# A change to a kernel

A Trainium2 kernel in raw Bass. Each change is traced through the code before it is run; then its result is given, and at the end why.

## The inputs

From the reference program:

~~~python
kernel_name = 'mk_adaln_attn_ffn_d2_seqx_r4_6bc801'
~~~

The reference program's inputs, by name, type and shape:

~~~text
x: float32 [2, 1024, 256]
itok_B_0_6: int32 [2]
itok_B_0_7: int32 [2]
itok_Sx32_0_1023: int32 [1024, 32]
condB_uprev: float32 [2]
itok_B_0_8: int32 [2]
mask_SxS_bk0: bool [1024, 1024]
mask_Sx32_bk1: bool [1024, 32]
L0_cond_down_w: float32 [8, 256, 128]
L0_cond_down_b: float32 [8, 128]
L0_cond_up_w: float32 [8, 128, 256]
L0_cond_up_b: float32 [8, 256]
L0_cond_ln_g: float32 [8, 256]
L0_cond_ln_b: float32 [8, 256]
L0_attn_key: float32 [4, 256, 256]
L0_attn_value: float32 [4, 256, 256]
L0_attn_time_maa_x: float32 [256]
L0_attn_time_maa_w: float32 [256]
L0_attn_time_maa_k: float32 [256]
L0_attn_time_maa_v: float32 [256]
L0_attn_time_maa_r: float32 [256]
L0_attn_time_maa_w1: float32 [256, 128]
L0_attn_time_maa_w2: float32 [4, 32, 256]
L0_attn_time_decay: float32 [256]
L0_attn_time_decay_w1: float32 [256, 64]
L0_attn_time_decay_w2: float32 [64, 256]
L0_attn_time_faaaa: float32 [4, 64]
L0_attn_W_r: float32 [256, 256]
L0_attn_W_k: float32 [256, 256]
L0_attn_W_v: float32 [256, 256]
L0_attn_W_o: float32 [256, 256]
L0_attn_ln_w: float32 [256]
L0_attn_ln_b: float32 [256]
L0_cond2_W1: float32 [256, 1024]
L0_cond2_b1: float32 [1024]
L0_cond2_W2: float32 [1024, 192]
L0_cond2_b2: float32 [192]
L0_cond2_We: float32 [8, 1024, 64]
L0_cond2_be: float32 [8, 64]
L0_ffn_Wg: float32 [256, 8]
L0_ffn_W1: float32 [8, 256, 1024]
L0_ffn_b1: float32 [8, 1024]
L0_ffn_W2: float32 [8, 1024, 256]
L0_ffn_b2: float32 [8, 256]
L1_cond_Wq: float32 [256, 256]
L1_cond_bq: float32 [256]
L1_cond_Wk: float32 [256, 256]
L1_cond_bk: float32 [256]
L1_cond_Wv: float32 [256, 256]
L1_cond_bv: float32 [256]
L1_cond_Wo: float32 [256, 256]
L1_cond_bo: float32 [256]
L1_attn_Wq: float32 [256, 16, 64]
L1_attn_Wk: float32 [256, 16, 64]
L1_attn_Wv: float32 [256, 16, 64]
L1_attn_Wo: float32 [16, 64, 256]
L1_cond2_W1: float32 [10, 256, 64]
L1_cond2_b1: float32 [10, 64]
L1_cond2_W2: float32 [10, 64, 256]
L1_cond2_b2: float32 [10, 256]
L1_cond2_gamma: float32 [10, 256]
L1_cond2_beta: float32 [10, 256]
L1_ffn_W_r: float32 [256, 256]
L1_ffn_W_k: float32 [256, 256]
L1_ffn_W_v: float32 [256, 256]
L1_ffn_mu_r: float32 [256]
L1_ffn_mu_k: float32 [256]
~~~

## The kernel

This version passes the check below. Parts that the changes do not touch are left out, as marked.

~~~python
from contextlib import ExitStack
import numpy as np
import concourse.bass as bass
from concourse import mybir
F32 = mybir.dt.float32
BF16 = mybir.dt.bfloat16
I32 = mybir.dt.int32
U32 = mybir.dt.uint32
U8 = mybir.dt.uint8
ALU = mybir.AluOpType
ACT = mybir.ActivationFunctionType
AX = mybir.AxisListType
P = 128
B = 2
S = 1024
D = 256
N = B * S
NT = N // P
TB_ = S // P
E = 8
FH = 1024
CAP = 512
ENG = ("pe", "act", "dve", "pool", "sp")
class Prog:
    def __init__(self, nc, ctx):
        self.nc, self.ctx = nc, ctx
        self.q = {e: [] for e in ENG}
        self.n = {}
        self.seen = {e: {} for e in ENG}
        self.sem = {}
        self.k = 0
        self.bar = []
        self.phase("p0")
    def new_sem(self, name):
        self.k += 1
        s = self.ctx.enter_context(self.nc.semaphore(f"{name}_{self.k}"))
        self.n[s] = 0
        return s
    def phase(self, name):
        for e in ("pe", "act", "dve", "pool"):
            self.sem[e] = self.new_sem(f"{name}_{e}")
    def wait(self, e, *hs):
        for h in hs:
            if h is None:
                continue
            if isinstance(h, list):
                self.wait(e, *h)
                continue
            s, v = h
            if self.seen[e].get(s, 0) < v:
                self.seen[e][s] = v
                self.q[e].append(lambda eng, s=s, v=v: eng.wait_ge(s, v))
    def op(self, e, fn, *waits, inc=True):
        self.wait(e, *waits)
        if not inc:
            self.q[e].append(lambda eng: fn(eng))
            return None
        s = self.sem[e]
        self.n[s] += 1
        self.q[e].append(lambda eng, s=s: fn(eng).then_inc(s, 1))
        return (s, self.n[s])
    def dma(self, e, sem, fn, *waits):
        self.wait(e, *waits)
        self.n[sem] += 16
        self.q[e].append(lambda eng, s=sem: fn(eng).then_inc(s, 16))
        return (sem, self.n[sem])
    def barrier(self, name):
        last = [(self.sem[e], self.n[self.sem[e]]) for e in ("pe", "act", "dve", "pool")]
        last = [h for h in last if h[1]]
        self.bar = last
        for e in ("pe", "act", "dve", "pool"):
            self.wait(e, *last)
        self.phase(name)
        return last
class Arena:
    def __init__(self, t, size):
        self.t, self.size, self.lo, self.hi = t, size, 0, size
    def up(self, n, dt=F32):
        a, self.lo = self.lo, self.lo + n
        assert self.lo <= self.hi, (self.lo, self.hi)
        v = self.t[:, a:a + n]
        return v if dt == F32 else v.bitcast(dt)
    def down(self, n):
        self.hi -= n
        assert self.lo <= self.hi, (self.lo, self.hi)
        return self.t[:, self.hi:self.hi + n]
CV = ["maa_x", "maa_w", "maa_k", "maa_v", "maa_r", "decay", "faaaa", "ln_w", "ln_b", "bq", "bk", "mu_r", "mu_k", "bo"]
CIDX = {n: 2 * i for i, n in enumerate(CV)}
CB1 = 2 * len(CV)
NCV = CB1 + 8 + 64
def build(nc, a, out, dbg=None):
    with ExitStack() as ctx:
        pr = Prog(nc, ctx)
        op, dma = pr.op, pr.dma
        WORDS = 52600
        arena = Arena(ctx.enter_context(nc.sbuf_tensor("arena", [P, WORDS], F32)), WORDS)
        PS = ctx.enter_context(nc.psum_tensor("PS", [P, 8, 512], F32))
        bank_free = [[] for _ in range(8)]
        bank_at = [0]
        def bank():
            i = bank_at[0]
            bank_at[0] = (i + 1) % 8
            return i, bank_free[i]
        def mm(out_, lhsT, rhs, start, stop, waits=(), inc=None):
            return op("pe", lambda e: e.matmul(out_, lhsT, rhs, start=start, stop=stop), *waits,
                      inc=stop if inc is None else inc)
        ident = arena.up(P)
# ... lines 108 to 111 left out
        X = arena.up(NT * D).rearrange("p (t c) -> p t c", t=NT)
# ... lines 113 to 117 left out
        def cv(name, c):
            i = CIDX[name] + c
            return cvec[:, i:i + 1]
# ... lines 121 to 127 left out
        def load_id(i, n):
            def f(e):
                regs[i] = e.value_load(ids[0:1, i:i + 1], min_val=0, max_val=n - 1)
            pr.wait("sp", h_ids)
            pr.q["sp"].append(f)
        def load(sem, dst, src, *waits):
            return dma("sp", sem, lambda e: e.dma_start(dst, src), *waits)
        def load_by(sem, dst, src_of, i, *waits):
            return dma("sp", sem, lambda e: e.dma_start(dst, src_of(regs[i])), *waits)
        def kmaj(name, c=2):
            return a[name].rearrange("(c p) n -> p c n", c=c)
        base0 = arena.lo
        Xg = nc.dram_tensor("xg", (2 * E * CAP, D), F32, kind="Internal").ap()
        Ye = nc.dram_tensor("ye", (E * CAP, D), F32, kind="Internal").ap()
        s_x = pr.new_sem("s_x")
        def adapter(tag, bi, K, n_ids, idx0, down, down_b, up, up_b, gb, srcT, dstT, waits, wb):
            sem = pr.new_sem("s_ad")
            wd, wu, small, bub, zT, xb, y, st = wb
            load_id(idx0 + bi, n_ids)
            load_by(sem, wd, lambda r: a[down].rearrange("e (c p) k -> e p c k", c=2)[bass.ds(r, 1)].rearrange("e p c k -> (e p) c k"), idx0 + bi, *waits)
            load_by(sem, wu[0:K], lambda r: a[up][bass.ds(r, 1)].rearrange("e k h -> (e k) h"), idx0 + bi)
            load_by(sem, small, lambda r: a[gb][bass.ds(r, 1)].rearrange("e p c -> (e p) c"), idx0 + bi)
            h_w = load_by(sem, bub, lambda r: a[up_b][bass.ds(r, 1)].rearrange("e h -> (e h)").partition_broadcast(P), idx0 + bi)
            xs = X[:, TB_ * bi:TB_ * bi + TB_, :]
            h_xb = op("pool", lambda e: e.tensor_tensor(xb, xs, bub.unsqueeze(1).broadcast_to([P, TB_, D]), ALU.add), h_w, *waits)
            hz = []
            yield
            for n in range(2):
                i, fr = bank()
                for c in range(2):
                    h = mm(PS[0:K, i, :], wd[:, c, :], srcT[:, c, 512 * n:512 * n + 512], c == 0, c == 1, [h_w, fr, waits])
                h = op("act", lambda e, i=i, n=n: e.activation(zT[0:K, 512 * n:512 * n + 512], PS[0:K, i, :], ACT.Relu, bias=small[0:K, 4:5]), h)
                bank_free[i] = [h]
# ... lines 161 to 195 left out
        def in_turns(gens):
            out_ = [None] * len(gens)
            live = list(range(len(gens)))
            while live:
                for g in list(live):
                    v = next(gens[g], "end")
                    if v == "end":
                        live.remove(g)
                    else:
                        out_[g] = v
            return out_
        def adapter_space(K):
            return (arena.up(2 * K).rearrange("p (c k) -> p c k", c=2), arena.up(D), arena.up(8)[:, 0:5], arena.up(D),
                    arena.up(S), arena.up(TB_ * D).rearrange("p (t c) -> p t c", t=TB_),
                    arena.up(TB_ * D).rearrange("p (t c) -> p t c", t=TB_), arena.up(96))
        def to_T(src, dst, waits, eng="act"):
            last = []
            for g in range(2):
                for c in range(2):
                    i, fr = bank()
                    for j in range(4):
                        t = 4 * g + j
                        h = op("pe", lambda e, i=i, j=j, t=t, c=c: e.transpose(PS[:, i, P * j:P * j + P], src[:, t, P * c:P * c + P], ident), fr, waits, inc=(j == 3))
                    if eng == "act":
                        h = op("act", lambda e, i=i, c=c, g=g: e.copy(dst[:, c, 512 * g:512 * g + 512], PS[:, i, :]), h)
# ... lines 221 to 225 left out
        def finish():
            last = [(pr.sem[e], pr.n[pr.sem[e]]) for e in ("pe", "act", "dve", "pool") if pr.n[pr.sem[e]]] or pr.bar
            s_o = pr.new_sem("s_o")
            for b in range(B):
                h = dma("sp", s_o, lambda e, b=b: e.dma_start(out.rearrange("(t p) c -> p t c", p=P)[:, TB_ * b:TB_ * b + TB_, :], X[:, TB_ * b:TB_ * b + TB_, :]), last)
            pr.wait("sp", h)
            with nc.Block() as block:
                for name, eng in (("sync", "sp"), ("tensor", "pe"), ("scalar", "act"), ("vector", "dve"), ("gpsimd", "pool")):
                    def run(e, items=pr.q[eng]):
                        for it in items:
                            it(e)
                    {"sync": block.sync, "tensor": block.tensor, "scalar": block.scalar, "vector": block.vector, "gpsimd": block.gpsimd}[name](run)
# ... lines 238 to 264 left out
        for b in range(B):
            load_id(2 + b, E)
            load(s_wc, Wc[b][:, :, 0:192], a["L0_cond2_W2"].rearrange("(f p) n -> p f n", f=8))
            load_by(s_wc, Wc[b][:, :, 192:256], lambda r: a["L0_cond2_We"].rearrange("e (f p) n -> e p f n", f=8)[bass.ds(r, 1)].rearrange("e p f n -> (e p) f n"), 2 + b)
            load(s_wc, bc[b][:, 0:192], a["L0_cond2_b2"].partition_broadcast(P))
            load_by(s_wc, bc[b][:, 192:256], lambda r: a["L0_cond2_be"][bass.ds(r, 1)].rearrange("e n -> (e n)").partition_broadcast(P), 2 + b)
        h_wc = load(s_wc, Wg, kmaj("L0_ffn_Wg"))
        pr.barrier("b")
        arena.lo = mark2
        def full():
            return arena.up(2 * S).rearrange("p (c s) -> p c s", c=2)
# ... lines 276 to 284 left out
        KR, RR = full(), full()
        rp = full()
        Wb = arena.up(P)
        PB = arena.up(P)
        TD = arena.up(16).rearrange("p (c n) -> p c n", c=2)
        KD = [arena.up(S) for _ in range(2)]
        ATb = arena.up(14 * P)
        def flat(z):
            return z.rearrange("p c s -> p (c s)")
        RP2 = [flat(z).rearrange("p (n a h l) -> p n a h l", n=8, a=8, h=2) for z in (kT, wT)]
        AS = flat(tmp)[:, 0:14 * P].rearrange("p (q m k) -> p q m k", q=7, m=2)
        TT = [z.rearrange("p (q m n h l) -> p q m n h l", q=7, m=2, n=4, h=2) for z in (ATb, flat(rT)[:, 0:14 * P])]
        SD = [flat(xx)[:, S * j:S * j + S].rearrange("p (n j) -> p n j", n=8) for j in range(2)]
# ... lines 298 to 303 left out
        for b in range(B):
# ... lines 305 to 322 left out
            for q, (f, nm) in enumerate(((0, "w"), (1, "k"), (2, "v"), (3, "r"))):
# ... lines 324 to 357 left out
                dT = {"k": kT, "v": vT, "r": rT}[nm]
                hh = []
                for c in range(2):
                    for n in range(2):
# ... lines 362 to 366 left out
                        bank_free[i] = [h]
                        hh.append(h)
                if nm == "v":
                    for t in range(0, TB_, 2):
# ... lines 371 to 375 left out
                        bank_free[i] = [h]
                        hh.append(h)
                rd[q % 2] = [hh]
                ek[nm] = hh
            hk, hv, hr = ek["k"], ek["v"], ek["r"]
            w4, r4, k4, v4 = (z.rearrange("p c (m l) -> p (c m) l", l=16) for z in (wT, rT, kT, vT))
# ... lines 382 to 400 left out
            rp5 = rp.rearrange("p c (n a l) -> p c n a l", n=8, a=8)
            def spread(c, eng, waits):
                h = op(eng, lambda e: e.memset(RP2[c], 0.0), waits)
                hs_ = []
                for hh_ in range(2):
                    rows = slice(64 * hh_, 64 * hh_ + 64)
                    hs_.append(op("act", lambda e, rows=rows, hh_=hh_: e.copy(RP2[c][rows, :, :, hh_, :], rp5[rows, c]), h, hrp))
                return hs_
            G4, y4 = (z.rearrange("p c (m l) -> p (c m) l", l=16) for z in (Gb, yl))
            rg4 = [z.rearrange("p c (m l) -> p (c m) l", l=16) for z in (rg, kT)]
# ... lines 411 to 414 left out
            for dl in range(17):
                L = 16 - dl
                if dl < 16:
                    dst = rg4[dl % 2]
                    if dl:
                        hrg = [op(eng, lambda e, ms=ms, dl=dl, L=L, dst=dst: e.tensor_tensor(dst[:, ms, 0:L], r4[:, ms, dl:16], G4[:, ms, 0:L], ALU.mult), hG, rg_rd[dl % 2])
                               for eng, ms in (("pool", slice(96, 128)), ("dve", slice(0, 96)))]
                        if dl < 15:
                            hG = op("dve", lambda e, dl=dl, L=L: e.tensor_tensor(G4[:, :, 0:L - 1], G4[:, :, 0:L - 1], w4[:, :, dl:15], ALU.mult), hrg, hw)
# ... lines 424 to 456 left out
            def rounds(c):
# ... lines 458 to 460 left out
                def turn(q0):
# ... lines 462 to 464 left out
                    for q in range(q0, q0 + nq):
                        for m in range(2):
                            o = 256 * (q - q0) + P * m
                            h = op("pe", lambda e, q=q, m=m, o=o: e.transpose(PS[:, i, o:o + P], AS[:, q - 1, m, :], ident), fr, ha[q], inc=(q == q0 + nq - 1 and m == 1))
                    as_new.append(h)
                    o = TT[c][:, q0 - 1:q0 - 1 + nq].rearrange("p q m n h l -> p (q m n h l)")
# ... lines 471 to 505 left out
            def states(c):
                i, fr = bank()
                for n in range(8):
                    for hh_ in range(2):
                        ch = P * c + 64 * hh_
                        h = mm(PS[64 * hh_:64 * hh_ + 64, i, 64 * n:64 * n + 64], KEs[c][:, P * n + 64 * hh_:P * n + 64 * hh_ + 64], vtok[:, n, ch:ch + 64], True, True, [fr, hKE[c], hv], inc=(n == 7 and hh_ == 1))
                hs = op("dve", lambda e: e.memset(St[:, c, 0, :], 0.0), hprev)
                for n in range(7):
# ... lines 514 to 519 left out
            def outputs(c):
                for g in range(2):
                    i, fr = bank()
                    for j in range(4):
# ... lines 524 to 526 left out
                        for hh_ in range(2):
                            r_, ch = 64 * hh_, P * c + 64 * hh_
                            h = mm(PS[r_:r_ + 64, i, o + 16:o + P].rearrange("p (q l) -> p q l", l=16), vtok[:, n, ch:ch + 64], TT[c][:, :, n // 4, n % 4, hh_, :], False, True, inc=(j == 3 and hh_ == 1))
                    ys = yl[:, c, 512 * g:512 * g + 512]
                    h = op("dve", lambda e, i=i, ys=ys: e.tensor_tensor(ys, ys, PS[:, i, :], ALU.add), h, hyl)
# ... lines 532 to 549 left out
            for g in range(32):
                h = op("dve", lambda e, g=g: e.bn_aggr(mv[:, g, :], st[:, 6 * g:6 * g + 6]), h if g == 0 else None)
            h = op("dve", lambda e: e.tensor_scalar(st[:, 256:288], mv[:, :, 1], 0.00064, None, ALU.add), h)
            h = op("act", lambda e: e.activation(st[:, 288:320], st[:, 256:288], ACT.Sqrt), h)
            h = op("dve", lambda e: e.reciprocal(st[:, 320:352], st[:, 288:320]), h)
            h = op("dve", lambda e: e.tensor_tensor(yg, yg, mv[:, :, 0:1].broadcast_to([P, 32, 64]), ALU.subtract), h)
            h = op("dve", lambda e: e.tensor_tensor(yg, yg, st[:, 320:352].unsqueeze(2).broadcast_to([P, 32, 64]), ALU.mult), h)
            hyn = h
            hT_n = []
            for c in range(2):
                for g in range(2):
                    i, fr = bank()
                    for j in range(4):
                        t = 4 * g + j
                        h = op("pe", lambda e, i=i, j=j, t=t, c=c: e.transpose(PS[:, i, P * j:P * j + P], ytok[:, t, P * c:P * c + P], ident), fr, hyn, inc=(j == 3))
                    h = op("act", lambda e, i=i, c=c, g=g: e.activation(tmp[:, c, 512 * g:512 * g + 512], PS[:, i, :], ACT.Identity, bias=cv("ln_b", c), scale=cv("ln_w", c)), h, as_rd)
                    bank_free[i] = [h]
                    hT_n.append(h)
            for t in range(0, TB_, 2):
                i, fr = bank()
                for j in range(2):
                    for k in range(2):
                        h = mm(PS[:, i, D * j:D * j + D], tmp[:, k, P * (t + j):P * (t + j) + P], Wo[:, k, :], k == 0, k == 1, [fr, hT_n])
                xs = X[:, TB_ * b + t:TB_ * b + t + 2, :]
                h = op("dve", lambda e, i=i, xs=xs: e.tensor_tensor(xs, xs, PS[:, i, :].rearrange("p (a c) -> p a c", a=2), ALU.add), h)
                bank_free[i] = [h]
            hprev = [(pr.sem[e], pr.n[pr.sem[e]]) for e in ("pe", "act", "dve", "pool")]
        bar = pr.barrier("c")
        if dbg == "x0":
            return finish()
        arena.lo = base0
        CN = arena.up(4 * S).bitcast(BF16).rearrange("p (t k) -> p t k", t=TB_)
        PM = arena.up(2 * S).bitcast(U8).rearrange("p (t k) -> p t k", t=TB_)
        e_mark = arena.lo
        C1 = arena.up(NT * D).rearrange("p (t c) -> p t c", t=NT)
        c_mark = arena.lo
        b2e = arena.up(E * D)
        s_b2 = pr.new_sem("s_b2")
        h_wc = [h_wc, load(s_b2, b2e, a["L0_ffn_b2"].rearrange("e c -> (e c)").partition_broadcast(P), bar)]
        NEX = 2
        exw = [(arena.up(2 * FH).rearrange("p (c n) -> p c n", c=2), arena.up(8 * D).rearrange("p (f n) -> p f n", f=8)) for _ in range(NEX)]
        h_ex = {}
        s_ex = [pr.new_sem("s_ex") for _ in range(NEX)]
        def get_w(e_, waits=()):
            load(s_ex[e_ % NEX], exw[e_ % NEX][0], a["L0_ffn_W1"][e_].rearrange("(c p) n -> p c n", c=2), *waits)
            h_ex[e_] = load(s_ex[e_ % NEX], exw[e_ % NEX][1], a["L0_ffn_W2"][e_].rearrange("(f p) n -> p f n", f=8))
        for e_ in range(NEX):
            get_w(e_, [bar])
        zt = arena.up(2048)
        iota = arena.up(S)
        pki = arena.up(TB_ * 32).bitcast(I32).rearrange("p (t j) -> p t j", t=TB_)
        pkf = arena.up(TB_ * 32).rearrange("p (t j) -> p t j", t=TB_)
        pkm = arena.up(TB_ * 8).bitcast(U8).rearrange("p (t j) -> p t j", t=TB_)
        hit = arena.up(S // 2).bitcast(BF16)
        pkmf = arena.up(TB_ * 32).rearrange("p (t j) -> p t j", t=TB_)
        s_pk = pr.new_sem("s_pk")
        load(s_pk, iota, a["k_iota"])
        load(s_pk, pki, a["idx"].rearrange("(t p) j -> p t j", p=P))
        load(s_pk, pkm, a["imask"].rearrange("(t p) j -> p t j", p=P))
        h_pk = load(s_pk, PM, a["pmask"].rearrange("(t p) k -> p t k", p=P))
        h = op("pool", lambda e: e.tensor_copy(pkf, pki), h_pk)
        h = op("pool", lambda e: e.tensor_scalar(pkf, pkf, 1.0, None, ALU.add), h)
        h2 = op("pool", lambda e: e.tensor_copy(pkmf, pkm), h_pk)
        h = op("pool", lambda e: e.tensor_tensor(pkf, pkf, pkmf, ALU.mult), h, h2)
        h = op("pool", lambda e: e.tensor_scalar(pkf, pkf, 1.0, None, ALU.subtract), h)
        h_pkf = h
        def count(eng, t, j, h):
            col = pkf[:, t, j:j + 1]
            if j == 0:
                return op(eng, lambda e: e.tensor_scalar(CN[:, t, :], iota, col, None, ALU.is_equal), h_pkf)
            if eng == "dve":
                return op(eng, lambda e: e.scalar_tensor_tensor(out=CN[:, t, :], in0=iota, scalar=col, in1=CN[:, t, :], op0=ALU.is_equal, op1=ALU.add), h)
            h = op(eng, lambda e: e.tensor_scalar(hit, iota, col, None, ALU.is_equal), h)
            return op(eng, lambda e: e.tensor_tensor(CN[:, t, :], CN[:, t, :], hit, ALU.add), h)
        cn_h = [None] * TB_
        cn_work = {"pool": [(t, j) for t in range(2) for j in range(32)] + [(7, j) for j in range(10)],
                   "dve": [(t, j) for t in range(2, 8) for j in range(10 if t == 7 else 0, 32)]}
        LB = nc.dram_tensor("prior", (S, S), F32, kind="Internal").ap()
        lbw, lbt = zt[:, 0:S], zt[:, S:2 * S]
        s_lb = pr.new_sem("s_lb")
        h_lb = [None] * TB_
        lb_at = []
        def prior(t):
            while later:
                later.pop()()
            busy = h_lb[lb_at[-1]] if lb_at else h_zero
            lb_at.append(t)
            h = op("dve", lambda e: e.tensor_scalar(lbw, CN[:, t, :], 1.0, None, ALU.max), cn_h[t], busy)
            h = op("act", lambda e: e.activation(lbw, lbw, ACT.Ln), h)
            h2 = op("dve", lambda e: e.tensor_scalar(lbt, CN[:, t, :], 0.0, 1e30, ALU.is_equal, ALU.mult), busy)
            later.append(lambda: h_lb.__setitem__(t, load(s_lb, LB[P * t:P * t + P, :], lbt, op("dve", lambda e: e.tensor_tensor(lbt, lbt, lbw, ALU.subtract), h, h2))))
        later = []
        def pump(eng, n):
            for _ in range(min(n, len(cn_work[eng]))):
                t, j = cn_work[eng].pop(0)
                cn_h[t] = count(eng, t, j, cn_h[t])
                if eng == "dve" and j in (4, 14):
                    while later:
                        later.pop()()
                if eng == "dve" and j == 31:
                    prior(t)
        pump("pool", 18)
        h = op("dve", lambda e: e.memset(zt, 0.0))
        s_z = pr.new_sem("s_z")
        for j in range(4):
            h_zero = dma("act", s_z, lambda e, j=j: e.dma_start(Xg[1024 * j:1024 * j + 1024, :].rearrange("(p r) c -> p (r c)", p=P), zt), h)
        xT1 = [arena.up(2 * S).rearrange("p (c s) -> p c s", c=2) for _ in range(B)]
        hb = [arena.up(8 * 512).rearrange("p (f s) -> p f s", f=8) for _ in range(2)]
        hb_rd = [[], []]
        xT_h = [to_T(X[:, TB_ * b:TB_ * b + TB_, :], xT1[b], [], "dve") for b in range(B)]
        def mlp_hidden(src, s0, w, bias, func, dst, waits):
            last = None
            for f in range(8):
                i, fr = bank()
                for k in range(2):
                    h = mm(PS[:, i, :], w[:, k, P * f:P * f + P], src[:, k, s0:s0 + 512], k == 0, k == 1, [fr, waits])
                last = op("act", lambda e, i=i, f=f: e.activation(dst[:, f, :], PS[:, i, :], func, bias=cvec[:, bias + f:bias + f + 1]), h)
                bank_free[i] = [last]
            return last
        def mlp_out(src, w, bias, dst, waits, dwaits):
            hs_ = []
            for t in range(0, 4, 2):
                i, fr = bank()
                for j in range(2):
                    for f in range(8):
                        h = mm(PS[:, i, D * j:D * j + D], src[:, f, P * (t + j):P * (t + j) + P], w[:, f, :], f == 0, f == 7, [fr, waits])
                h2 = op("dve", lambda e, i=i, t=t: e.tensor_tensor(dst[:, t:t + 2, :], PS[:, i, :].rearrange("p (a c) -> p a c", a=2), bias.unsqueeze(1).broadcast_to([P, 2, D]), ALU.add), h, dwaits)
                bank_free[i] = [h2]
                hs_.append(h2)
            return h, hs_
        pend = None
        hC = []
        for q in range(5):
            pump("dve", 7)
            if q < 4:
                b, n = q // 2, q % 2
                hh = mlp_hidden(xT1[b], 512 * n, W1c, CB1, ACT.Gelu, hb[q % 2], [h_wc, xT_h[b], hb_rd[q % 2]])
            if pend is not None:
                pq, ph = pend
                hp, hs_ = mlp_out(hb[pq % 2], Wc[pq // 2], bc[pq // 2], C1[:, 4 * pq:4 * pq + 4, :], [ph], [h_wc])
                hb_rd[pq % 2] = [hp]
                hC += hs_
            pend = (q, hh) if q < 4 else None
        xr0, xr1 = (z.rearrange("p c s -> p (c s)") for z in xT1)
        hT_ = [to_T(C1[:, TB_ * b:TB_ * b + TB_, :], xT1[b], [hC], "dve") for b in range(B)]
        rt = arena.up(1600)
        at = [0]
        def ra(n):
            at[0] += n
            return rt[:, at[0] - n:at[0]]
        def v8(z):
            return z.rearrange("p (t e) -> p t e", e=8)
        PR, M8, OH, PQ = ra(128), ra(128), ra(256), ra(256)
        IX = ra(128).bitcast(U32)
        IXF = ra(32).rearrange("p (k t) -> p k t", k=2)
        BS = ra(256)
        s1, s2, wk, posk, keep, sl, tk = (ra(32).rearrange("p (k t) -> p k t", k=2) for _ in range(7))
        cnt = ra(8)
        WK = ra(32).rearrange("p (k t) -> p k t", k=2)
        SI = ra(32).bitcast(I32).rearrange("p (k t) -> p k t", k=2)
        GI = ra(32).bitcast(I32).rearrange("p (k t) -> p k t", k=2)
        i, fr = bank()
        for t in range(NT):
            for k in range(2):
                h = mm(PS[:, i, 8 * t:8 * t + 8], xT1[t // 8][:, k, P * (t % 8):P * (t % 8) + P], Wg[:, k, :], k == 0, k == 1, [fr, hT_, h_wc], inc=(t == NT - 1 and k == 1))
        LG = v8(PS[:, i, 0:128])
        def dv(fn, *w):
            return op("dve", fn, *w)
# ... lines 718 to 731 left out
        h = dv(lambda e: e.tensor_copy(IXF, v8(IX)[:, :, 0:2].rearrange("p t k -> p k t")), h3)
        iota8 = kslot[:, 0:8]
        OHv = OH.rearrange("p (k t e) -> p k t e", k=2, t=16)
        for k in range(2):
            hoh = dv(lambda e, k=k: e.tensor_tensor(OHv[:, k], iota8.unsqueeze(1).broadcast_to([P, 16, 8]), IXF[:, k, :].unsqueeze(2).broadcast_to([P, 16, 8]), ALU.is_equal), h, h_wc)
        h = dv(lambda e: e.tensor_tensor(s1[:, 0, :], M8k[:, 0, :], M8k[:, 1, :], ALU.add), h2)
        h = dv(lambda e: e.tensor_scalar(s1[:, 0, :], s1[:, 0, :], 1e-9, None, ALU.add), h)
        h = dv(lambda e: e.reciprocal(s2[:, 0, :], s1[:, 0, :]), h)
        hwk = dv(lambda e: e.tensor_tensor(wk, M8k, s2[:, 0:1, :].broadcast_to([P, 2, 16]), ALU.mult), h)
        i, fr = bank()
        h = mm(PS[:, i, 0:256], triu, OH, True, True, [fr, hoh])
        h = mm(PS[:, i, 256:512], onesm, OH, True, True)
        BSv = BS.rearrange("p (k t e) -> p k t e", k=2, t=16)
        TOT = PS[:, i, 256:512].rearrange("p (k t e) -> p k t e", k=2, t=16)
        PQv = PQ.rearrange("p (k t e) -> p k t e", k=2, t=16)
        h0_ = dv(lambda e: e.memset(BSv[:, :, 0, :], -1.0), h)
        for t in range(1, NT):
            h0_ = dv(lambda e, t=t: e.tensor_tensor(BSv[:, :, t, :], BSv[:, :, t - 1, :], TOT[:, :, t - 1, :], ALU.add), h0_)
        h1 = dv(lambda e: e.tensor_tensor(cnt, BSv[:, 0, 15, :], TOT[:, 0, 15, :], ALU.add), h0_)
        h1 = dv(lambda e: e.tensor_scalar(cnt, cnt, 1.0, float(CAP), ALU.add, ALU.min), h1)
        h2 = dv(lambda e, i=i: e.tensor_tensor(PQ, PS[:, i, 0:256], BS, ALU.add), h0_)
        bank_free[i] = [h2]
        h2 = dv(lambda e: e.tensor_tensor(PQv[:, 1], PQv[:, 1], cnt.unsqueeze(1).broadcast_to([P, 16, 8]), ALU.add), h2, h1)
        h2 = dv(lambda e: e.tensor_tensor(PQ, PQ, OH, ALU.mult), h2)
        h2 = dv(lambda e: e.tensor_reduce(posk, PQv, AX.X, ALU.add), h2)
        h3 = dv(lambda e: e.tensor_scalar(keep, posk, float(CAP), None, ALU.is_lt), h2)
        h4 = dv(lambda e: e.scalar_tensor_tensor(out=sl, in0=IXF, scalar=float(CAP), in1=posk, op0=ALU.mult, op1=ALU.add), h2)
        hWK = dv(lambda e: e.tensor_tensor(WK, wk, keep, ALU.mult), hwk, h3)
        h5 = dv(lambda e: e.tensor_tensor(sl, sl, keep, ALU.mult), h3, h4)
        hGI = dv(lambda e: e.tensor_copy(GI, sl), h5)
        trash = kslot[:, 8:24]
        h6 = dv(lambda e: e.tensor_scalar(tk, keep, -1.0, 1.0, ALU.mult, ALU.add), h3)
        for k in range(2):
            h7 = dv(lambda e, k=k: e.tensor_scalar(s1[:, k, :], trash, float(N * k), None, ALU.add), h)
        h7 = dv(lambda e: e.tensor_tensor(tk, tk, s1, ALU.mult), h6, h7)
        h7 = dv(lambda e: e.tensor_tensor(sl, sl, tk, ALU.add), h7, hGI)
        hSI = dv(lambda e: e.tensor_copy(SI, sl), h7)
        s_sc = pr.new_sem("s_sc")
        for k in range(2):
            for t in range(NT):
                h_sc = dma("pool", s_sc, lambda e, k=k, t=t: e.indirect_dma_start(
                    Xg[:, :], bass.IndirectOffsetOnAxis(ap=SI[:, k, t:t + 1].bitcast(U32), axis=0), C1[:, t, :], None), hSI, hC, h_zero)
        pump("pool", 56)
        xg = [arena.up(4 * D).rearrange("p (t c) -> p t c", t=4) for _ in range(2)]
        xgT = [xr0[:, 1024 * j:1024 * j + 1024].rearrange("p (c s) -> p c s", c=2) for j in range(2)]
        ye = [xr1[:, 1024 * j:1024 * j + 1024].rearrange("p (t c) -> p t c", t=4) for j in range(2)]
        xg_rd, xgT_rd, ye_rd = [[]] * 3, [[]] * 2, [[]] * 2
        s_xg = [pr.new_sem("s_xg") for _ in range(2)]
        s_ye = [pr.new_sem("s_ye") for _ in range(2)]
        hb_rd = [[(pr.sem["pe"], pr.n[pr.sem["pe"]])]] * 2
        h_yst = []
        h_xg = {}
        def get_x(e_):
            h_xg[e_] = load(s_xg[e_ % 2], xg[e_ % 2], Xg[CAP * e_:CAP * e_ + CAP, :].rearrange("(t p) c -> p t c", p=P), h_sc, xg_rd[e_ % 2])
        for e_ in range(2):
            get_x(e_)
        pend = None
        for e_ in range(E + 1):
            pump("dve", 10 if e_ < E else 0)
            if e_ in (E - 2, E):
                while later:
                    later.pop()()
                prior(e_ // E)
            if e_ == E:
                later.pop()()
            if e_ < E:
                u = e_ % 2
                T_ = []
                for c in range(2):
                    i, fr = bank()
                    for j in range(4):
                        h = op("pe", lambda e, i=i, j=j, c=c, u=u: e.transpose(PS[:, i, P * j:P * j + P], xg[u][:, j, P * c:P * c + P], ident), fr, h_xg[e_], inc=(j == 3))
                    h2 = op("act", lambda e, i=i, c=c, e_=e_: e.copy(xgT[e_ % 2][:, c, :], PS[:, i, :]), h, xgT_rd[e_ % 2])
                    bank_free[i] = [h2]
                    T_.append(h2)
                xg_rd[u] = [h]
                if e_ + 2 < E:
                    get_x(e_ + 2)
                w1e, w2e = exw[e_ % NEX]
                hh = mlp_hidden(xgT[e_ % 2], 0, w1e, CB1 + 8 + 8 * e_, ACT.Gelu_apprx_tanh, hb[e_ % 2], [h_ex[e_], T_, hb_rd[e_ % 2]])
                xgT_rd[e_ % 2] = [(pr.sem["pe"], pr.n[pr.sem["pe"]])]
                pump("dve", 9)
            if pend is not None:
                pe_, ph = pend
                hp, hs_ = mlp_out(hb[pe_ % 2], exw[pe_ % NEX][1], b2e[:, D * pe_:D * pe_ + D], ye[pe_ % 2], [ph], [h_wc, ye_rd[pe_ % 2]])
                hb_rd[pe_ % 2] = [hp]
                h = load(s_ye[pe_ % 2], Ye[CAP * pe_:CAP * pe_ + CAP, :].rearrange("(t p) c -> p t c", p=P), ye[pe_ % 2], hs_)
                ye_rd[pe_ % 2] = [h]
                h_yst.append(h)
                if pe_ + NEX < E:
                    get_w(pe_ + NEX, [hp])
            pend = (e_, hh) if e_ < E else None
        done_x = [(pr.sem[e], pr.n[pr.sem[e]]) for e in ("pe", "act", "dve", "pool")] + [h_sc, h_yst]
        gt = [zt[:, D * j:D * j + D] for j in range(8)]
        s_g = [pr.new_sem("s_g") for _ in range(8)]
        gt_rd = [[] for _ in range(8)]
        hx_ = [None] * NT
        def combine(t):
            for k in range(2):
                u = (2 * t + k) % 8
                h = dma("pool", s_g[u], lambda e, k=k, t=t, u=u: e.indirect_dma_start(
                    gt[u], None, Ye[:, :], bass.IndirectOffsetOnAxis(ap=GI[:, k, t:t + 1].bitcast(U32), axis=0)), h_yst, gt_rd[u], hGI, h_lb)
                h = dv(lambda e, k=k, t=t, u=u: e.scalar_tensor_tensor(out=X[:, t, :], in0=gt[u], scalar=WK[:, k, t:t + 1], in1=X[:, t, :], op0=ALU.mult, op1=ALU.add), h, hx_[t], hWK)
                hx_[t] = h
                gt_rd[u] = [h]
        for t in range(TB_):
            combine(t)
        x_rdy = [[hx_[TB_ - 1]], None]
        def phase_e(ebar, x_rdy):
            arena.lo = e_mark
            arena.hi = hi0
            FP = [nc.dram_tensor(f"parts{k}", (3, D, S), BF16, kind="Internal").ap() for k in range(4)]
            Wall = arena.up(8 * D)
            Wq4, Wk4, Wv4, Wo4 = (Wall[:, 2 * D * j:2 * D * j + 2 * D].rearrange("p (c n) -> p c n", c=2) for j in range(4))
            bvb = arena.up(D)
            xT4 = arena.up(2 * S).rearrange("p (c s) -> p c s", c=2)
            LOb = arena.up(S)
            K6 = arena.up(8 * S).bitcast(BF16).rearrange("p (h s) -> p h s", h=16)
            Q6 = [arena.up(8 * P).bitcast(BF16).rearrange("p (h s) -> p h s", h=16) for _ in range(2)]
            V4 = [arena.up(TB_ * 272).rearrange("p (t h j) -> p t h j", t=TB_, h=16) for _ in range(2)]
            X4T = [arena.down(2 * S).rearrange("p (c s) -> p c s", c=2) for _ in range(2)]
            Oc = arena.up(2 * S).rearrange("p (t c) -> p t c", t=TB_)
            Ab = [arena.up(S) for _ in range(2)]
            Sb = [arena.up(S) for _ in range(3)]
            Pt = [arena.up(S) for _ in range(8)]
            Tb = arena.up(S)
            OT = arena.up(512)
            mr = arena.up(8)
            rc = arena.up(16)
            ub = arena.up(8)
            s_e = pr.new_sem("s_e")
            for w_, n_ in ((Wq4, "Wq"), (Wk4, "Wk"), (Wv4, "Wv"), (Wo4, "Wo")):
                load(s_e, w_, kmaj("L1_cond_" + n_), ebar)
            h_we = load(s_e, bvb, a["L1_cond_bv"].partition_broadcast(P))
            QF = X4T[0]
            HM = X4T[1].rearrange("p c s -> p (c s)").bitcast(BF16).rearrange("p (k c s) -> p k c s", k=2, c=2)
            LO = LOb.bitcast(BF16).rearrange("p (c s) -> p c s", c=2)
            s_fp = [pr.new_sem("s_fp") for _ in range(4)]
            s_k6 = [pr.new_sem("s_k6") for _ in range(4)]
            s_q6 = [pr.new_sem("s_q6") for _ in range(2)]
            h_fp, h_k6, h_v4 = {}, {}, {}
            stg = []
            xt_rd = []
            SBK, PBK, OBK = [(0, 1), (2, 3)], [4, 5, 6], 7
            p_at = [0]
            p_fr = [list(bank_free[i]) for i in PBK]
            def pbank():
                u = p_at[0] % 3
                p_at[0] += 1
                return PBK[u], u
            def get_k(b, g4):
                for g, part in enumerate((0, 1, 0, 2, 0, 1)):
                    h_k6[b, g4] = dma("sp", s_k6[g4], lambda e, g=g, part=part: e.dma_start(
                        K6[16 * g:16 * g + 16, 4 * g4:4 * g4 + 4, :], FP[2 * b + 1][part].rearrange("(h r) s -> r h s", r=16)[:, 4 * g4:4 * g4 + 4, :]), h_fp[2 * b + 1], k_fr[g4])
            def prep(b):
# ... lines 887 to 898 left out
                for kq in (1, 0):
                    w_, bias_, sc = ((Wq4, "bq", -0.25), (Wk4, "bk", 1.0))[kq]
                    hq = []
                    for c in range(2):
                        for n in range(2):
# ... lines 904 to 910 left out
                            yield
                    hh = []
                    for c in range(2):
                        h = op("act", lambda e, c=c: e.copy(HM[:, 0, c], QF[:, c]), hq, stg)
                        h = dv(lambda e, c=c: e.tensor_tensor(QF[:, c], QF[:, c], HM[:, 0, c], ALU.subtract), h)
                        yield
                        h = op("act", lambda e, c=c: e.copy(HM[:, 1, c], QF[:, c]), h)
                        hh.append(dv(lambda e, c=c: e.tensor_tensor(LO[:, c], QF[:, c], HM[:, 1, c], ALU.subtract), h, stg))
                        yield
                    j = 2 * b + kq
                    for part, src in ((0, HM[:, 0]), (1, HM[:, 1]), (2, LO)):
                        hd = dma("sp", s_fp[j], lambda e, j=j, part=part, src=src: e.dma_start(FP[j][part].rearrange("(c p) s -> p c s", p=P), src), hh)
                    h_fp[j] = hd
                    stg = [hd]
                    if kq and b == 0:
                        for g4 in range(4):
                            get_k(0, g4)
# ... lines 928 to 942 left out
            if dbg == "x1":
                return
            s_u = pr.new_sem("s_u")
            h_u = load(s_u, ub[:, 0:B], a["u"].rearrange("o b -> (o b)").partition_broadcast(P), pr.bar)
            h = op("act", lambda e: e.activation(ub[:, 2:4], ub[:, 0:2], ACT.Exp, scale=-5.0), h_u)
            h = op("pool", lambda e: e.tensor_scalar(ub[:, 2:4], ub[:, 2:4], 10.0, None, ALU.mult), h)
# ... lines 949 to 952 left out
            SP_, LD_ = ub[:, 4:6], ub[:, 6:8]
            h_one = [op("pool", lambda e, v=v: e.memset(v[:, :, :, 16:17], 1.0)) for v in V4]
            s_fr = [[], []]
            h_oz = dv(lambda e: e.memset(PS[:, OBK, :], 0.0), pr.bar)
            sb_fr, pt_fr, ab_fr = [[], [], []], [[] for _ in range(8)], [[], []]
            q_fr = [[], []]
            h_q6, h_ab = {}, {}
            s_ab = [pr.new_sem("s_ab") for _ in range(2)]
            def get_q(m):
                b, t = m // TB_, m % TB_
                for g, part in enumerate((0, 0, 1, 0, 2, 1)):
                    h_q6[m] = dma("sp", s_q6[m % 2], lambda e, g=g, part=part, b=b, t=t, m=m: e.dma_start(
                        Q6[m % 2][16 * g:16 * g + 16], FP[2 * b][part].rearrange("(h r) s -> r h s", r=16)[:, :, P * t:P * t + P]), q_fr[m % 2], h_fp[2 * b])
            def bias(m, part):
                b, t = m // TB_, m % TB_
                A, T = Ab[m % 2], Tb
                if part == 0:
                    h_ab[m] = load(s_ab[m % 2], A, LB[P * t:P * t + P, :], ab_fr[m % 2], h_lb, pr.bar)
                    return
                hh, h2 = h_ab[m], h_ab.get(m - 1)
                hh = op("pool", lambda e: e.tensor_scalar(A, A, SP_[:, b:b + 1], 1.0, ALU.mult, ALU.mult), hh, h_u)
                h2 = op("pool", lambda e: e.tensor_scalar(T, PM[:, t, :], -1.0, 1.0, ALU.mult, ALU.add), h2, h_u)
                h2 = op("pool", lambda e: e.tensor_scalar(T, T, LD_[:, b:b + 1], 1.0, ALU.mult, ALU.mult), h2)
                h_ab[m] = op("pool", lambda e: e.tensor_tensor(A, A, T, ALU.add), hh, h2)
            Tb1 = X4T[1]
            Tb2 = K6.rearrange("p h s -> p (h s)").bitcast(F32)[:, 0:2 * S].rearrange("p (c s) -> p c s", c=2)
# ... lines 979 to 987 left out
            def scores(z):
# ... lines 989 to 991 left out
                for n in range(2):
                    h = mm(PS[:, bk[n], :], Q6[m % 2][0:96, h_, :], K6[0:96, h_, 512 * n:512 * n + 512], True, True, [s_fr[z % 2], h_q6[m], h_k6[b, h_ // 4]], inc=(n == 1))
                if h_ % 4 == 3 and m == TB_ - 1:
                    k_fr[h_ // 4] = [h]
                    get_k(1, h_ // 4)
# ... lines 997 to 1007 left out
            def expo(z):
                sbt, acc = Sb[z % 3], mr[:, z % 4:z % 4 + 1]
                h = op("act", lambda e: e.activation(sbt, sbt, ACT.Exp, bias=acc, scale=-1.0), st_[z])
                mr_rd[z] = h
                st_[z] = h
            def turn(z):
                sbt, ptt = Sb[z % 3], Pt[z % 8]
                hs_ = []
                for g in range(2):
                    i, u = pbank()
                    for j in range(4):
                        k = 4 * g + j
                        h = op("pe", lambda e, i=i, j=j, k=k: e.transpose(PS[:, i, P * j:P * j + P], sbt[:, P * k:P * k + P], ident), p_fr[u], st_[z], inc=(j == 3))
                    eng = "dve" if g == 0 else "act"
                    if eng == "dve":
                        h2 = dv(lambda e, i=i: e.tensor_copy(ptt[:, 0:512], PS[:, i, :]), h, pt_fr[z % 8])
                    else:
                        h2 = op("act", lambda e, i=i, g=g: e.copy(ptt[:, 512 * g:512 * g + 512], PS[:, i, :]), h, pt_fr[z % 8])
                    p_fr[u] = [h2]
                    hs_.append(h2)
                sb_fr[z % 3] = [h]
                st_[z] = hs_
            def values(z, ks):
                nonlocal o_fr, ot_rd
# ... lines 1032 to 1034 left out
                for k in ks:
                    for d in range(4):
                        r = 32 * d
                        h = mm(PS[r:r + 17, OBK, P * g:P * g + P], V4[b][:, k, h_ + d, :], Pt[(z + d) % 8][:, P * k:P * k + P], k == 0, k == 7, [[st_[z + x] for x in range(4)], o_fr, h_v4[b], h_one], inc=(k == 7 and d == 3))
                if ks[-1] < 7:
                    return
# ... lines 1041 to 1045 left out
            def gather(m):
                nonlocal ot_rd
                i, u = pbank()
                for j in range(4):
                    h = op("pe", lambda e, j=j: e.transpose(PS[:, i, P * j:P * j + P], OT[:, P * j:P * j + P], ident), p_fr[u], ot_h[-4:], inc=(j == 3))
                ot_rd = [h]
                p_fr[u] = None
                return i, u, h
            def normal(m, i, u, h):
                ov = PS[:, i, :].rearrange("p (h j) -> p h j", h=16)
                h = dv(lambda e: e.reciprocal(rc, ov[:, :, 16]), h)
                h = dv(lambda e: e.tensor_tensor(Oc[:, m % TB_, :].rearrange("p (h j) -> p h j", h=16), ov[:, :, 0:16], rc.unsqueeze(2).broadcast_to([P, 16, 16]), ALU.mult), h, oc_fr)
                p_fr[u] = [h]
                return h
            def closing(b, h):
                nonlocal oc_fr
                Ot = (Tb2 if b else Tb1)
                hs_ = []
                for g in range(2):
                    for c in range(2):
# ... lines 1066 to 1071 left out
                        p_fr[u] = [h3]
                        hs_.append(h3)
                        yield
                for c in range(2):
                    for n in range(2):
                        i, u = pbank()
                        for k in range(2):
                            h2 = mm(PS[:, i, :], Wo4[:, k, P * c:P * c + P], Ot[:, k, 512 * n:512 * n + 512], k == 0, k == 1, [p_fr[u], hs_])
                        h3 = op("act", lambda e, i=i, c=c, n=n: e.activation(X4T[b][:, c, 512 * n:512 * n + 512], PS[:, i, :], ACT.Identity, bias=cv("bo", c)), h2)
                        p_fr[u] = [h3]
# ... lines 1082 to 1089 left out
            NZ = len(items)
            for z in range(NZ + 12):
                if z >= 20 and z % 2:
                    next(extra, None)
                if z < NZ:
                    if items[z][1] in (3, 7) and items[z][0] + 1 < B * TB_:
                        bias(items[z][0] + 1, items[z][1] // 4)
                    scores(z)
                if 2 <= z < NZ + 2:
                    turn(z - 2)
                if z < NZ:
                    expo(z)
                if z >= 5 and (z - 5) // 4 < NZ // 4 and (z - 5) % 4:
                    values((z - 5) // 4 * 4, ((0, 1, 2), (3, 4, 5), (6, 7))[(z - 5) % 4 - 1])
                if z >= 23 and (z - 23) % 16 == 0:
                    m = (z - 23) // 16
                    h = normal(m, *gather(m))
# ... lines 1107 to 1120 left out
        for _ in attend:
# ... lines 1122 to 1126 left out
        if dbg == "c2":
            hh = []
            for b in range(B):
                for t in range(TB_):
# ... lines 1131 to 1136 left out
        def phase_f():
            arena.lo = base0
            fbar = pr.bar
            Wq5, Wk5, Wv5 = (arena.up(2 * FH).rearrange("p (c n) -> p c n", c=2) for _ in range(3))
            Wo5 = arena.up(8 * D).rearrange("p (f n) -> p f n", f=8)
# ... lines 1142 to 1198 left out
            def geom(t):
                k0 = max(t - 1, 0)
                k1 = min(t + 2, 8)
                return k0, k1, P * (k1 - k0)
# ... lines 1203 to 1231 left out
            def scale(z):
                u, t = steps[z]
                w = geom(t)[2] + 64
                g = 2 * (z % 4)
                h = dv(lambda e: e.reciprocal(sm[:, g:g + 2], sm[:, g:g + 2]), state["e", z])
                hd = []
                for d in range(2):
                    pbt = Pb[(2 * z + d) % 6]
                    hd.append(op("pool", lambda e, pbt=pbt, d=d: e.tensor_scalar(pbt[:, 0:w], pbt[:, 0:w], sm[:, g + d:g + d + 1], 1.0, ALU.mult, ALU.mult), h))
                state["d", z] = hd
# ... lines 1242 to 1281 left out
            def project(b, t, i=7):
                for k in range(8):
                    h = mm(PS[:, i, 0:D], yT[b][:, k, P * t:P * t + P], Wo5[:, k, :], k == 0, k == 7, [bfree[i], y_at[b]])
                xs = X[:, TB_ * b + t, :]
                h = dv(lambda e: e.tensor_tensor(xs, xs, PS[:, i, 0:D], ALU.add), h)
                bfree[i] = [h]
            for c in range(8):
                chunk(0, c, c)
            NZ = len(steps)
# ... lines 1291 to 1309 left out
        def phase_g():
# ... lines 1311 to 1322 left out
            R = arena.up(TB_ * D).rearrange("p (t c) -> p t c", t=TB_)
# ... lines 1324 to 1365 left out
def layouts(i):
# ... lines 1367 to 1375 left out
    def col(v):
        return v.reshape(-1, P).T
# ... lines 1378 to 1383 left out
    def gb(g, b, bd):
        e = g.shape[0]
        pad = np.zeros((e, P, 1), np.float32)
        pad[:, :bd.shape[1], 0] = bd
        return np.concatenate([g.reshape(e, 2, P).transpose(0, 2, 1), b.reshape(e, 2, P).transpose(0, 2, 1), pad], axis=2)
# ... lines 1389 to 1407 left out
    NEG = np.float32(-1e9)
# ... lines 1409 to 1416 left out
def kernel(**inputs):
    import concourse.bacc as _bacc
    from concourse.bass_utils import run_bass_kernel_spmd as _run
    nc = _bacc.Bacc("TRN2", target_bir_lowering=False, num_devices=1)
    arrays, aps = {}, {}
    for name, v in layouts(inputs).items():
        arrays[f"in_{name}"] = v
        aps[name] = nc.dram_tensor(f"in_{name}", v.shape, mybir.dt.from_np(v.dtype), kind="ExternalInput").ap()
    out = nc.dram_tensor("out_0", (N, D), F32, kind="ExternalOutput").ap()
    build(nc, aps, out)
    r = _run(nc, [arrays], core_ids=[0])
    return r.results[0]["out_0"].reshape(B, S, D)
~~~

## The check

Each version is built for the chip and then run in the instruction-level simulator with its race detector on. The run must end, and the outputs must be finite and agree with the reference within bounds. A version can fail by a data race, a semaphore race, a deadlock, NaN or inf, wrong values, a read of memory that it has not written, or a refusal by the build. The simulator fills memory that was never written with NaN and refuses most reads of bytes that still belong to an earlier tile.

## Change 1, to the kernel above

~~~diff
--- before.py
+++ after.py
@@ -589,12 +589,13 @@
         NEX = 2
         exw = [(arena.up(2 * FH).rearrange("p (c n) -> p c n", c=2), arena.up(8 * D).rearrange("p (f n) -> p f n", f=8)) for _ in range(NEX)]
         h_ex = {}
-        s_ex = [pr.new_sem("s_ex") for _ in range(NEX)]
-        def get_w(e_, waits=()):
-            load(s_ex[e_ % NEX], exw[e_ % NEX][0], a["L0_ffn_W1"][e_].rearrange("(c p) n -> p c n", c=2), *waits)
-            h_ex[e_] = load(s_ex[e_ % NEX], exw[e_ % NEX][1], a["L0_ffn_W2"][e_].rearrange("(f p) n -> p f n", f=8))
+        s_ex = [[pr.new_sem("s_ex") for _ in range(NEX)] for _ in range(2)]
+        def get_w(e_, layer, waits=()):
+            src = (a["L0_ffn_W1"][e_].rearrange("(c p) n -> p c n", c=2), a["L0_ffn_W2"][e_].rearrange("(f p) n -> p f n", f=8))[layer]
+            h_ex[e_, layer] = load(s_ex[layer][e_ % NEX], exw[e_ % NEX][layer], src, *waits)
         for e_ in range(NEX):
-            get_w(e_, [bar])
+            get_w(e_, 0, [bar])
+            get_w(e_, 1)
         zt = arena.up(2048)
         iota = arena.up(S)
         pki = arena.up(TB_ * 32).bitcast(I32).rearrange("p (t j) -> p t j", t=TB_)
@@ -622,8 +623,8 @@
             h = op(eng, lambda e: e.tensor_scalar(hit, iota, col, None, ALU.is_equal), h)
             return op(eng, lambda e: e.tensor_tensor(CN[:, t, :], CN[:, t, :], hit, ALU.add), h)
         cn_h = [None] * TB_
-        cn_work = {"pool": [(t, j) for t in range(2) for j in range(32)] + [(7, j) for j in range(10)],
-                   "dve": [(t, j) for t in range(2, 8) for j in range(10 if t == 7 else 0, 32)]}
+        cn_work = {"pool": [(t, j) for t in range(2) for j in range(32)] + [(7, j) for j in range(4)],
+                   "dve": [(t, j) for t in range(2, 8) for j in range(4 if t == 7 else 0, 32)]}
         LB = nc.dram_tensor("prior", (S, S), F32, kind="Internal").ap()
         lbw, lbt = zt[:, 0:S], zt[:, S:2 * S]
         s_lb = pr.new_sem("s_lb")
@@ -643,7 +644,7 @@
             for _ in range(min(n, len(cn_work[eng]))):
                 t, j = cn_work[eng].pop(0)
                 cn_h[t] = count(eng, t, j, cn_h[t])
-                if eng == "dve" and j in (4, 14):
+                if eng == "dve" and j == 8:
                     while later:
                         later.pop()()
                 if eng == "dve" and j == 31:
@@ -771,7 +772,7 @@
             for t in range(NT):
                 h_sc = dma("pool", s_sc, lambda e, k=k, t=t: e.indirect_dma_start(
                     Xg[:, :], bass.IndirectOffsetOnAxis(ap=SI[:, k, t:t + 1].bitcast(U32), axis=0), C1[:, t, :], None), hSI, hC, h_zero)
-        pump("pool", 56)
+        pump("pool", 50)
         xg = [arena.up(4 * D).rearrange("p (t c) -> p t c", t=4) for _ in range(2)]
         xgT = [xr0[:, 1024 * j:1024 * j + 1024].rearrange("p (c s) -> p c s", c=2) for j in range(2)]
         ye = [xr1[:, 1024 * j:1024 * j + 1024].rearrange("p (t c) -> p t c", t=4) for j in range(2)]
@@ -787,7 +788,7 @@
             get_x(e_)
         pend = None
         for e_ in range(E + 1):
-            pump("dve", 10 if e_ < E else 0)
+            pump("dve", 10 if e_ < E else 200)
             if e_ in (E - 2, E):
                 while later:
                     later.pop()()
@@ -808,18 +809,20 @@
                 if e_ + 2 < E:
                     get_x(e_ + 2)
                 w1e, w2e = exw[e_ % NEX]
-                hh = mlp_hidden(xgT[e_ % 2], 0, w1e, CB1 + 8 + 8 * e_, ACT.Gelu_apprx_tanh, hb[e_ % 2], [h_ex[e_], T_, hb_rd[e_ % 2]])
+                hh = mlp_hidden(xgT[e_ % 2], 0, w1e, CB1 + 8 + 8 * e_, ACT.Gelu_apprx_tanh, hb[e_ % 2], [h_ex[e_, 0], T_, hb_rd[e_ % 2]])
                 xgT_rd[e_ % 2] = [(pr.sem["pe"], pr.n[pr.sem["pe"]])]
+                if e_ + NEX < E:
+                    get_w(e_ + NEX, 0, xgT_rd[e_ % 2])
                 pump("dve", 9)
             if pend is not None:
                 pe_, ph = pend
-                hp, hs_ = mlp_out(hb[pe_ % 2], exw[pe_ % NEX][1], b2e[:, D * pe_:D * pe_ + D], ye[pe_ % 2], [ph], [h_wc, ye_rd[pe_ % 2]])
+                hp, hs_ = mlp_out(hb[pe_ % 2], exw[pe_ % NEX][1], b2e[:, D * pe_:D * pe_ + D], ye[pe_ % 2], [ph, h_ex[pe_, 1]], [h_wc, ye_rd[pe_ % 2]])
                 hb_rd[pe_ % 2] = [hp]
                 h = load(s_ye[pe_ % 2], Ye[CAP * pe_:CAP * pe_ + CAP, :].rearrange("(t p) c -> p t c", p=P), ye[pe_ % 2], hs_)
                 ye_rd[pe_ % 2] = [h]
                 h_yst.append(h)
                 if pe_ + NEX < E:
-                    get_w(pe_ + NEX, [hp])
+                    get_w(pe_ + NEX, 1, [hp])
             pend = (e_, hh) if e_ < E else None
         done_x = [(pr.sem[e], pr.n[pr.sem[e]]) for e in ("pe", "act", "dve", "pool")] + [h_sc, h_yst]
         gt = [zt[:, D * j:D * j + D] for j in range(8)]
~~~

### Trace

1. The diff, hunk by hunk.
 - Hunk 1: `s_ex` becomes two lists of two semaphores (layer, slot). `get_w(e_, layer, waits)` loads one half of `exw[e_ % 2]`. `h_ex` is keyed `(e_, layer)`. The initial loads are `get_w(e_, 0, [bar])` and `get_w(e_, 1)`.
 - Hunk 2: pool count items for t=7 go from 10 to 4, and DVE starts t=7 at j=4.
 - Hunk 3: the drain of `later` moves from j in (4, 14) to j == 8.
 - Hunk 4: `pump("pool", 56)` becomes 50.
 - Hunk 5: at e_ == E the DVE pump goes from 0 to 200.
 - Hunk 6: `mlp_hidden` waits on `h_ex[e_, 0]`, a W1 load is issued after it, `mlp_out` waits on `h_ex[pe_, 1]`, and the W2 load keeps `[hp]`.

2. Argument forms. `get_w(e_, 0, [bar])` unpacks to one argument `bar`, a list, which `wait` recurses into. `get_w(e_ + NEX, 0, xgT_rd[e_ % 2])` unpacks a one-element list into the tuple `(sem, n)`, which `s, v = h` accepts. `get_w(pe_ + NEX, 1, [hp])` gives the tuple `hp`. `src` is picked by `layer`, with the same two access patterns as before, and `exw[..][layer]` has the matching shapes: (p, 2, 1024) and (p, 8, 256).

3. Does the initial `get_w(e_, 1)`, with no wait, overwrite memory from the earlier phase? It sits on the sp queue behind `get_w(e_, 0, [bar])` and the `b2e` load, both of which put waits for `bar` in that queue. A wait blocks the issuing sequencer, so the unguarded load is issued only after `bar` is met. This is an issue order against a completed wait, not a completion order between DMAs. It holds.

4. W1 overwritten while still read? At e_=0, `mlp_hidden` reads `exw[0][0]` on PE, with its last matmul incrementing. Then `xgT_rd[0] = [(pe sem, n)]`, where n includes that last increment. `get_w(2, 0, ...)` waits for n on sp, then writes `exw[0][0]`. Non-stop matmuls carry no increment, but the Trainium skill's TensorE page says matmuls complete in program order, so n covers all 16. The middle trip e_=3 loads expert 5 into slot 1 after hidden 3. The last is e_=5, loading expert 7; at e_=6, 6 + 2 < 8 is false. `mlp_out(5)` reads only `exw[1][1]`, disjoint from W1's tile.

5. Is W2 ready and protected? `mlp_out(hb[..], exw[..][1], ..., [ph, h_ex[pe_, 1]], ...)` puts both into `mm`'s waits, and `wait` flattens the nested list, so PE waits for W2 itself. The W2 reload for pe_+2 waits on `hp`, the last matmul of `mlp_out(pe_)`. For pe_=0, expert 2's load is recorded at e_=1, and its key `(2, 1)` exists before e_=3 uses it. For pe_=5, key `(7, 1)` is recorded at e_=6 and read at e_=8. Keys `(e, 0)` are made at iteration e-2 and read at e.

6. Semaphore counts. Each `s_ex[layer][slot]` goes 16, 32, 48, 64 for four experts. Can two loads on one semaphore be in flight, as the Trainium skill's DMA page warns? The second W1 load in slot 0 waits on hidden(0), whose matmuls waited for 16. The second W2 load waits on `hp`, whose matmuls waited for `h_ex[pe_, 1]`. So there is one in flight per semaphore. Two more semaphores are taken in all.

7. Does the earlier sp wait make a cycle? sp now stops at `get_w(e_+2, 0)` until hidden(e_) is done, with the Ye store of e_-1 and any LB store behind it. Hidden(e_) needs xg, W1, ACT's transposed copies and the older `mlp_out(e_-2)`. `mlp_out(e_-1)` comes later on PE and needs the store of e_-3, which sp holds earlier. Every handle is created when its producer is appended, and each queue runs in append order, so every wait points to an earlier record. There is no cycle.

8. Item counts. Pool: 64 + 4 = 68, pumped 18 + 50 = 68. DVE: 5 × 32 + 28 = 188. Pumps: 5 × 7 = 35, then 8 × 19 = 152, which is 187. One item, (7, 31), remains, and `pump("dve", 200)` at e_=8 takes it through `min(n, len)`. All 32 j values for t=7 are covered: 0–3 on pool, 4–31 on DVE.

9. Hand-over of `CN[:, 7, :]`. DVE's first item there is (7, 4), number 160, recorded in the pump after hidden(6). `cn_h[7]` then holds pool's j=3 handle from `pump("pool", 50)`, and the DVE branch passes `h` to `op`. Pool's j=0 writes the row with `is_equal`, so no unwritten bytes are accumulated.

10. Is the `later` list right with j == 8? Prior(2) comes at item 31, in the q=4 pump, with `busy = h_zero`. Items 32–34 follow. (3, 8) is item 40, in e_=0, and it drains the list. Prior(3), (4) and (5) come at items 63, 95 and 127, drained at 72, 104 and 136. Entering e_=6, 149 items are done and the pump of 10 ends at item 158 = (6, 30). `later` is empty there, and `prior(0)` appends one entry.

11. Then `pump("dve", 9)` takes item 159 = (6, 31): prior(6) first drains, setting `h_lb[0]`, and reads `h_lb[lb_at[-1]]` = `h_lb[0]`, a real handle. Items 160–167 are (7, 4) to (7, 11), and (7, 8) drains prior(6). At e_=7 no drain is due.

12. At e_=8 item (7, 31) calls prior(7) with `busy = h_lb[6]`. The following `while later` sets `h_lb[7]`, `prior(1)` has `busy = h_lb[7]`, and `later.pop()()` finds exactly one entry. All eight `h_lb` entries are set before `combine` uses them.

13. Reuse of `lbw` and `lbt`: each prior waits on `busy`, the previous LB store, whose own wait was the subtract that reads both halves. The ACT Ln feeds that subtract through `h`. A longer delay between Ln and subtract leaves no other writer, since the next prior drains first. Gathers into `gt` (on `zt`) wait for `h_lb`, now including the late stores of 7 and 1.

14. Later users. `done_x` is taken after the loop, so it includes the last DVE item reading `iota`. Both `exw` halves have PE as final reader, in the same `done_x`. The call that passes the barrier to `phase_e` is left out and is not changed. No new operand kind or engine appears, and no SBUF is added.

15. Weighing. No fault was met. The riskiest new access is the W1 reload while other PE work continues; `get_w(e_ + NEX, 0, xgT_rd[e_ % 2])` closes it, and `[ph, h_ex[pe_, 1]]` closes the split W2 read. The count and prior bookkeeping adds up. The forecast is that the version passes.

Verdict before the run: it passes the check (chance of passing: 95 in 100).

### Result

The version passed the check.

## Why change 1 passed

A near version produced NaN or inf:

~~~text
NonfiniteError: prior has 131072 nan elements, 100%
~~~

From that version to this one:

~~~diff
--- before.py
+++ after.py
@@ -789,5 +789,5 @@
         pend = None
         for e_ in range(E + 1):
-            pump("dve", 10 if e_ < E else 0)
+            pump("dve", 10 if e_ < E else 200)
             if e_ in (E - 2, E):
                 while later:
~~~

The fragile place is the count of DVE items. With `range(4 if t == 7 else 0, 32)` the list holds 5 × 32 + 28 = 188 items, while the pumps give 5 × 7 + 8 × (10 + 9) = 187. Item (7, 31) is left, and only `if eng == "dve" and j == 31: prior(t)` queues row block 7 of `LB`.

`pump("dve", 10 if e_ < E else 200)` takes it at `e_ == E`; `min(n, len(cn_work[eng]))` bounds the call. `prior(7)` then runs, `while later` appends its store, and `prior(1)` follows.

With 0 in place of 200, nothing writes `LB[896:1024]`. `h_lb[7]` stays None, and `wait` skips None silently, so `bias` reads that block with no complaint from the waits. The message fits: "prior has 131072 nan elements" is 128 × 1024, one row block of the tensor `"prior"`, and memory never written is NaN.

The kernel before the change was safe with 0, because its list held 5 × 32 + 22 = 182 items against the same 187. The rule is from the code: every item must be pumped before its result is read.

The trace in hindsight. The forecast was right. Steps 8 and 12 decided it: 188 items, 187 pumped, and the last taken at e_=8. Step 3 is false in one detail: "both of which put waits for `bar` in that queue". The `b2e` load comes first, and `seen` then suppresses the repeated wait in `get_w`; the unguarded load still sits behind that first wait, so its conclusion stands. Step 13 is too wide in "each prior waits on `busy`, the previous LB store": the first, `prior(2)`, has `busy = h_zero`, the zero-fill DMAs that read `zt`, as step 10 says; its conclusion stands. Step 15 names the W1 reload as riskiest, though the near run failed on the item count that step 8 had closed. The pass settles in the simulator the doubts on W1 and W2 reuse and on a cycle; on a chip they are not run. Only step 14 touches left-out lines: the call that passes the barrier to `phase_e` is not printed, so how `done_x` reaches it cannot be read here.

To carry over. When work items move between engines that drain lists by fixed pump counts, add up items against pumps for each list, and check that the item which triggers the final store is taken before its reader is queued.
